# A change to a kernel

A Trainium2 kernel in raw Bass. Each change is traced through the code before it is run; then its result is given, and at the end why.

## The inputs

From the reference program:

~~~python
kernel_name = 'mk_xattn_ffn_d2_seqx_r2_65d3b3'
~~~

The reference program's inputs, by name, type and shape:

~~~text
x: float32 [16, 100, 512]
ctx_1024: float32 [16, 722, 512]
mask_BxS2_bf0: bool [16, 722]
mask_BxS2_bk1: bool [16, 722]
L0_xattn_wq: float32 [512, 512]
L0_xattn_wk: float32 [512, 512]
L0_xattn_wv: float32 [512, 512]
L0_xattn_wo: float32 [512, 512]
L0_xattn_bo: float32 [512]
L0_ffn_norm_w: float32 [512]
L0_ffn_gate_w: float32 [8, 512]
L0_ffn_gate_b: float32 [8]
L0_ffn_mlp1_w: float32 [8, 1024, 512]
L0_ffn_mlp1_b: float32 [8, 1024]
L0_ffn_mlp2_w: float32 [8, 512, 512]
L0_ffn_mlp2_b: float32 [8, 512]
L1_xattn_U_w: float32 [512, 512]
L1_xattn_D_param: float32 [1, 512]
L1_ffn_wg: float32 [512, 8]
L1_ffn_W1: float32 [8, 512, 2048]
L1_ffn_b1: float32 [8, 2048]
L1_ffn_W2: float32 [8, 2048, 512]
L1_ffn_b2: float32 [8, 512]
~~~

## The kernel

This version passes the check below. Parts that the changes do not touch are left out, as marked.

~~~python
from contextlib import ExitStack
import numpy as np
import concourse.bass as bass
from concourse import mybir
F32 = mybir.dt.float32
F32R = mybir.dt.float32r
I32 = mybir.dt.int32
U8 = mybir.dt.uint8
ALU = mybir.AluOpType
ACT = mybir.ActivationFunctionType
AX = mybir.AxisListType
P = 128
BATCH, Q, D = 16, 100, 512
KEYS = 722
KH = KEYS // 2
KTILES = -(-KEYS // P)
KLAST = KEYS - (KTILES - 1) * P
DC = D // P
HEADS, HD = 16, 32
HPC = P // HD
TOKENS = BATCH * Q
GROUPS = 4
GT = TOKENS // GROUPS
BPG = BATCH // GROUPS
# ... lines 25 to 27 left out
BLK = 256
# ... lines 29 to 43 left out
        self.eng, self.sem, self.value = eng, sem, 0
# ... lines 45 to 48 left out
class Scope(ExitStack):
# ... lines 50 to 57 left out
    def sb(self, name, shape, dt=F32):
        return self.enter_context(self.nc.sbuf_tensor(f"{self.stage}_{name}", shape, dt))
    def ps(self, name, shape, dt=F32):
        return self.enter_context(self.nc.psum_tensor(f"{self.stage}_{name}", shape, dt))
    def sem(self, name):
        self.signals.append(self.nc.alloc_semaphore(f"{self.stage}_{name}"))
        return self.signals[-1]
    def sems(self, name, n):
        return [self.sem(f"{name}{i}") for i in range(n)]
def load_constants(nc, io, k):
    with Scope(nc, "const") as s:
# ... lines 69 to 71 left out
        with nc.Block() as block:
# ... lines 73 to 77 left out
            def _(pool):
# ... lines 79 to 83 left out
                step(pool.affine_select(out=k.before[:, :], in_=k.ones[:, :], compare_op=ALU.is_gt, fill=0.0,
# ... lines 85 to 130 left out
def high(act, dst, src, func=ACT.Copy):
    return act.activation(dst, src, func)
def low(eng, dst, src, upper):
    return eng.tensor_tensor(dst, src, upper.bitcast(F32), ALU.subtract)
# ... lines 135 to 137 left out
def norm_and_project(nc, io, k, name, weight, w_parts, out, steps, source=None, cleared=()):
    with Scope(nc, name) as s:
# ... lines 140 to 145 left out
        whole = s.sb("whole", [P, 2, GT])
# ... lines 147 to 149 left out
        w_loaded, w_h_ready, w_l_ready = s.sem("w_loaded"), s.sem("w_h_ready"), s.sem("w_l_ready")
# ... lines 151 to 155 left out
        proj_done, acc_free = s.sem("proj_done"), s.sem("acc_free")
        part_h_ready, part_l_ready = s.sem("part_h_ready"), s.sem("part_l_ready")
        out_stored = s.sem("out_stored")
        with nc.Block() as block:
            @block.sync
            def _(sp):
                for g in range(GROUPS):
                    at = slice(g * BPG, (g + 1) * BPG)
                    if source is not None:
                        sp.dma_start(k.x[:, at, :], source[:, at, :]).then_inc(x_loaded[g], 16)
# ... lines 166 to 170 left out
                for dst in cleared:
                    flat = dst.rearrange("(p r) d -> p (r d)", p=P)
                    for at in range(0, flat.shape[1], width):
                        sp.dma_start(flat[:, at:at + width], zeros[:, :]).then_inc(zeros_stored, 16)
# ... lines 175 to 184 left out
            def _(pool):
# ... lines 186 to 188 left out
                low(pool, w_parts[1][:, :, :], w[:, :, :], w_parts[0][:, :, :]).then_inc(w_l_ready, 1)
            @block.vector
            def _(dve):
                step = Chain(dve, own)
                dve.sem_inc(turned_free, 2)
                if source is not None:
# ... lines 195 to 206 left out
                def lower_rows(b, half):
                    dve.wait_ge(rows_h_ready, b + 1)
                    at = bass.ds(b * Q, Q)
                    low(dve, rows_l[:, :, at], turned[:, half, 0:DC * Q].rearrange("p (c q) -> p c q", c=DC),
                        rows_h[:, :, at]).then_inc(turned_free, 1)
# ... lines 212 to 215 left out
                dve.sem_inc(acc_free, DC)
                dve.sem_inc(part_l_ready, 2)
                def take(g, m):
                    dve.wait_ge(proj_done, g * DC + (m + 1))
                    dve.wait_ge(part_l_ready, g * DC + (m + 1))
                    steps(dve, whole[:, m % 2, :], acc[:, m, 0:GT], m).then_inc(acc_free, 1)
                def lower_out(g, m):
                    dve.wait_ge(part_h_ready, g * DC + (m + 1))
                    at = bass.ds(g * GT, GT)
                    low(dve, parts[1][:, m, at], whole[:, m % 2, :], parts[0][:, m, at]).then_inc(part_l_ready, 1)
# ... lines 226 to 242 left out
            def _(act):
                def upper_rows(b, half):
                    act.wait_ge(turn_done, b + 3)
                    high(act, rows_h[:, :, bass.ds(b * Q, Q)],
                         turned[:, half, 0:DC * Q].rearrange("p (c q) -> p c q", c=DC)).then_inc(rows_h_ready, 1)
                def group(g, more):
                    for m in range(DC):
# ... lines 250 to 252 left out
                        high(act, parts[0][:, m, bass.ds(g * GT, GT)], whole[:, m % 2, :]).then_inc(part_h_ready, 1)
                def upper_weights():
                    act.wait_ge(w_loaded, 16)
                    high(act, w_parts[0][:, :, :], w[:, :, :]).then_inc(w_h_ready, 1)
                if source is not None:
# ... lines 258 to 260 left out
                if source is None:
# ... lines 262 to 268 left out
            def _(pe):
                def turn(b, half):
                    pe.wait_ge(norm_done, b + 1)
                    pe.wait_ge(turned_free, b + 1)
                    for c in range(DC):
                        mm = pe.transpose(turned[:, half, c * Q:(c + 1) * Q],
                                          rows[:, half, c * P:(c + 1) * P], k.ident[0:Q, 0:Q])
                    mm.then_inc(turn_done, 1)
                def group(g, more):
                    pe.wait_ge(turned_free, 2 + BPG + g * BPG)
                    for m in range(DC):
                        if more:
                            turn((g + 1) * BPG + m, m % 2)
                        pe.wait_ge(acc_free, g * DC + (m + 1))
                        for c in range(DC):
                            cols, at = slice(m * P, (m + 1) * P), bass.ds(g * GT, GT)
                            mm = times(pe, acc[:, m, 0:GT], [part[:, c, cols] for part in w_parts],
                                       (rows_h[:, c, at], rows_l[:, c, at]), c == 0, c == DC - 1)
                        mm.then_inc(proj_done, 1)
                pe.sem_inc(turn_done, 2)
                for b in range(BPG):
                    turn(b, b % 2)
                pe.wait_ge(w_l_ready, 1)
                with pe.Fori(0, GROUPS - 1) as g:
                    group(g, True)
                group(GROUPS - 1, False)
def row(t, b):
    return t[:, bass.ds(b, 1), :].rearrange("p a d -> p (a d)")
def first_attention(nc, io, k):
    SIDES = ((0, KEYS // 2 + 1), (KEYS // 2 + 1, KEYS // 2 - 1))
    N = SIDES[0][1]
    TRIPLE = 3 * HD
    K_CHUNKS = 2 * DC
    CHUNKS = K_CHUNKS + KTILES
    FIRST = 2
    assert CHUNKS + FIRST <= HEADS
    PER = CHUNKS + 1
    PAIR = 2 * HPC
    order = [("k", 0, 0), ("k", 1, 0), ("k", 0, 1), ("k", 1, 1)] + [("v", t, 0) for t in range(KTILES)] + \
# ... lines 308 to 314 stand in the diff
        wo = s.sb("wo", [P, DC, D])
        bo = s.sb("bo", [Q, D])
# ... lines 317 to 322 stand in the diff
        neg_max = s.sb("neg_max", [Q, 2])
        total = s.sb("total", [Q, 2])
        inv_total = s.sb("inv_total", [Q, 2])
        probs = s.sb("probs", [Q, 2, KEYS])
        probs_t = s.sb("probs_t", [P, 2, KTILES, Q])
        out_t = s.sb("out_t", [P, DC, Q])
        x = s.sb("x", [Q, 2, D])
        scores = s.ps("scores", [P, 2, 2, D])
        turned = s.ps("turned", [P, 2, D])
        heads_out = s.ps("heads_out", [P, D])
        proj = s.ps("proj", [P, D])
        wk_loaded, wv_loaded, wo_loaded, w_h_ready, w_l_ready = (
# ... lines 335 to 340 stand in the diff
        turn_done, probs_t_ready, values_done = s.sem("turn_done"), s.sem("probs_t_ready"), s.sem("values_done")
        out_t_ready, prepared_psum = s.sem("out_t_ready"), s.sem("prepared_psum")
        x_loaded, x_stored = s.sems("x_loaded", 2), s.sems("x_stored", 2)
        summed = s.sem("summed")
        bo_added, x_added = s.sem("bo_added"), s.sem("x_added")
        PACKED = 16 * 3 * HPC
        def index(b, c):
            return CHUNKS + PER * b + c
        def k_index(c):
            return c if c < K_CHUNKS // 2 else c - KTILES
        def bank(n, c):
            return heads_out if n is None and c % 2 else proj
        def side_keys(side):
            return slice(SIDES[side][0], sum(SIDES[side]))
        def scores_of(h):
            return scores[0:Q, h % 2, :, :].rearrange("p s n -> p (s n)")[:, 2:2 * D]\
                .rearrange("p (s n) -> p s n", s=2)[:, :, 0:N - 1]
        with nc.Block() as block:
            @block.sync
            def _(sp):
                def load_ctx(b):
                    sp.dma_start(ctx_t[:, :, :], io["ctx_t"][bass.ds(b, 1)].rearrange("a p c n -> p (a c) n"))\
                      .then_inc(ctx_loaded, 16)
                def load_q(b, half):
                    for group, part in enumerate(PARTS[0]):
                        for j in range(HPC):
                            dst = q_pack[group * HD:(group + 1) * HD, half, :, :].bitcast(F32)\
                                .rearrange("p (m j) q -> p j m q", j=HPC)[:, j, :, :]
                            sp.dma_start(dst, io["q_parts"][part, j * HD:(j + 1) * HD, :, bass.ds(b * Q, Q)])\
                              .then_inc(q_loaded[half], 16)
                def pack(pair):
                    for j in range(HPC):
                        for group, part in enumerate(PARTS[1]):
                            dst = k_pack[group * HD:(group + 1) * HD, pair * PAIR:(pair + 1) * PAIR, :].bitcast(F32)\
                                .rearrange("p (m j) n -> p j m n", j=HPC)[:, j, :, :]
                            sp.dma_start(dst, keys[part][j * HD:(j + 1) * HD, :, :].bitcast(F32))\
                              .then_inc(packed[pair], 16)
                def load_x(b, half):
                    sp.dma_start(x[:, half, :], row(io["x"], b)).then_inc(x_loaded[half], 16)
                sp.dma_start(vals[:, 0, 0:DC, :], io["wk"]).then_inc(wk_loaded, 16)
                load_ctx(0)
                sp.dma_start(vals[:, 1, 0:DC, :], io["wv"]).then_inc(wv_loaded, 16)
                load_q(0, 0)
                load_q(1, 1)
                sp.dma_start(wo[:, :, :], io["wo"]).then_inc(wo_loaded, 16)
                sp.dma_start(bo[:, :], io["bo"].partition_broadcast(Q)).then_inc(wo_loaded, 16)
                load_x(0, 0)
                load_x(1, 1)
                sp.wait_ge(ctx_l_ready, 2)
                load_ctx(1)
# ... lines 391 to 397 stand in the diff
                        sp.wait_ge(ctx_l_ready, 2 * b + 4)
# ... lines 399 to 405 stand in the diff
                    sp.wait_ge(x_added, b + 1)
                    sp.dma_start(row(io["x1"], b), x[:, half, :]).then_inc(x_stored[half], 16)
                    if after:
                        sp.wait_ge(x_stored[half], 16 * i + 16)
                        load_x(b + 2, half)
                with sp.Fori(0, BATCH // 2 - 1) as i:
                    for half in range(2):
                        batch(2 * i + half, i, half, True, True)
                batch(BATCH - 2, BATCH // 2 - 1, 0, True, False)
                batch(BATCH - 1, BATCH // 2 - 1, 1, False, False)
                for half in range(2):
                    sp.wait_ge(x_stored[half], 16 * (BATCH // 2))
            @block.gpsimd
            def _(pool):
                def split_side(b, side):
                    pool.wait_ge(ctx_h_ready, 2 * b + (side + 1))
                    at = side_keys(side)
                    low(pool, ctx_l[:, :, at], ctx_t[:, :, at], ctx_h[:, :, at]).then_inc(ctx_l_ready, 1)
                def add_bo(i, half):
                    pool.wait_ge(x_loaded[half], 16 * i + 16)
                    pool.tensor_tensor(x[:, half, :], x[:, half, :], bo[:, :], ALU.add).then_inc(bo_added, 1)
                for side in range(2):
                    split_side(0, side)
                pool.wait_ge(wo_loaded, 32)
                add_bo(0, 0)
                for side in range(2):
                    split_side(1, side)
                add_bo(0, 1)
                with pool.Fori(0, BATCH // 2 - 1) as i:
                    for half in range(2):
                        for side in range(2):
                            split_side(2 * i + (half + 2), side)
                        add_bo(i + 1, half)
                pool.wait_ge(bo_added, BATCH)
            @block.tensor
            def _(pe):
                def make_chunk(n, c, half):
                    kind, m, side = order[c]
                    out = bank(n, c)
                    if n is not None:
                        pe.wait_ge(bank_free, index(n, c) + 1)
                    elif c:
                        pe.wait_ge(bank_free, c)
                    if kind == "k":
                        w = SIDES[side][1]
                        for d in range(DC):
                            mm = times(pe, out[:, 0:w], [part[:, d, m * P:(m + 1) * P] for part in wk],
                                       [part[:, d, side_keys(side)] for part in (ctx_h, ctx_l)], d == 0, d == DC - 1)
                    else:
                        w = P if m < KTILES - 1 else KLAST
# ... lines 456 to 458 left out
                    mm.then_inc(proj_done, 1)
                def make_scores(g, h, half):
                    pe.matmul(scores[0:Q, h % 2, 0, 2:2 + N], q_pack[:, half, h, :], k_pack[:, h, 0:N],
                              start=True, stop=True)
                    pe.matmul(scores[0:Q, h % 2, 1, 0:N], q_pack[:, half, h, :], k_pack[:, h, KEYS - N:KEYS],
                              start=True, stop=True).then_inc(scores_done, 1)
                def turn(g, h):
                    pe.wait_ge(probs_ready, g + 1)
                    pe.wait_ge(probs_t_ready, g + 1)
                    for t in range(KTILES):
                        n = P if t < KTILES - 1 else KLAST
# ... lines 470 to 472 left out
                def times_values(g, h, half):
                    pe.wait_ge(probs_t_ready, g + 2)
                    m, j = divmod(h, HPC)
                    for t in range(KTILES):
                        n = P if t < KTILES - 1 else KLAST
                        mm = pe.matmul(heads_out[HD * j:HD * (j + 1), m * Q:(m + 1) * Q],
                                       vals[0:n, half, t, h * HD:(h + 1) * HD], probs_t[0:n, h % 2, t, :],
                                       start=(t == 0), stop=(t == KTILES - 1), tile_position=(0, HD * j))
                    mm.then_inc(values_done, 1)
                def project_out(b, n):
                    pe.wait_ge(out_t_ready, b + 2)
                    pe.wait_ge(bank_free, n + 1)
                    for c in range(DC):
                        mm = pe.matmul(proj[0:Q, :], out_t[:, c, :], wo[:, c, :], start=(c == 0), stop=(c == DC - 1))
                    mm.then_inc(proj_done, 1)
                def step(b, i, h, half, more):
                    g = b * HEADS + h
                    if h <= HEADS - 2:
                        if h + 1 == PAIR:
                            pe.wait_ge(packed[1], PACKED * b + PACKED)
                        pe.wait_ge(exp_done, g)
                        make_scores(g + 1, h + 1, half)
                    elif more:
                        if h == HEADS - 1:
                            pe.wait_ge(packed[0], PACKED * b + 2 * PACKED)
                            pe.wait_ge(q_loaded[1 - half], (16 * 3 * HPC) * (i + half) + 16 * 3 * HPC)
                        pe.wait_ge(exp_done, g)
                        make_scores(g + 1, h + 1 - HEADS, 1 - half)
                    if more and FIRST <= h < FIRST + CHUNKS:
                        c = h - FIRST
# ... lines 503 to 505 left out
                def finish_step(b, h, half, more):
                    g = b * HEADS + h
                    if h < HEADS or more:
                        turn(g, h % HEADS)
# ... lines 510 to 512 left out
                def batch(b, i, half, more):
                    for h in range(FIRST, HEADS + 1):
                        step(b, i, h, half, more)
                        finish_step(b, h, half, more)
                    if more:
                        step(b + 1, None, 1, 1 - half, more)
                        project_out(b, index(b, CHUNKS))
                        finish_step(b + 1, 1, 1 - half, True)
                    else:
                        project_out(b, index(b, 0))
                pe.sem_inc(turn_done, 2)
                pe.sem_inc(values_done, 2)
                pe.wait_ge(prepared_psum, 1)
                pe.wait_ge(w_l_ready, 1)
                pe.wait_ge(ctx_l_ready, 1)
                for c in range(CHUNKS):
                    if c == 2:
                        pe.wait_ge(ctx_l_ready, 2)
                    if c == K_CHUNKS // 2:
                        pe.wait_ge(w_l_ready, 2)
                    make_chunk(None, c, 0)
                pe.wait_ge(packed[0], PACKED)
                pe.wait_ge(q_loaded[0], 16 * 3 * HPC)
                pe.wait_ge(wo_loaded, 32)
                make_scores(0, 0, 0)
                make_scores(1, 1, 0)
                turn(0, 0)
                pe.wait_ge(bank_free, 1 + CHUNKS)
                step(0, None, 1, 0, True)
                finish_step(0, 1, 0, True)
                with pe.Fori(0, BATCH // 2 - 1) as i:
                    for half in range(2):
                        batch(2 * i + half, i, half, True)
                batch(BATCH - 2, BATCH // 2 - 1, 0, True)
                batch(BATCH - 1, BATCH // 2 - 1, 1, False)
            @block.scalar
            def _(act):
                def take_chunk(n, c, b_k, half):
                    kind, m, side = order[c]
                    if kind == "v" and n is None:
                        return
                    act.wait_ge(proj_done, (index(n, c) if n is not None else c) + 1)
                    if kind == "k":
                        pair = m // 2
                        if n is not None and m % 2 == 0 and side == 0:
                            act.wait_ge(packed[1 - pair], PACKED * n + (PACKED if pair == 0 else 2 * PACKED))
                        elif m == 2 and side == 0:
                            act.wait_ge(packed[0], PACKED)
                        high(act, keys[0][:, m % 2, side_keys(side)], bank(n, c)[:, 0:SIDES[side][1]])\
                            .then_inc(k_h_ready, 1)
                    else:
                        w = P if m < KTILES - 1 else KLAST
                        act.activation(vals[0:w, half, m, :], proj[0:w, :], ACT.Copy).then_inc(bank_free, 1)
                def exponentials(g, h):
                    act.wait_ge(max_ready, g + 1)
                    act.wait_ge(turn_done, g + 1)
                    act.activation(probs[:, h % 2, :].rearrange("p (s n) -> p s n", s=2), scores_of(h),
                                   ACT.Exp, bias=neg_max[:, h % 2:h % 2 + 1],
                                   accum_out=total[:, h % 2:h % 2 + 1]).then_inc(exp_done, 1)
                def copy_turned(g, h):
                    act.wait_ge(turn_done, g + 3)
                    act.wait_ge(values_done, g + 1)
                    act.activation(probs_t[:, h % 2, :, :].rearrange("p (s t) q -> p s (t q)", s=2),
                                   turned[:, :, 0:3 * Q], ACT.Copy).then_inc(probs_t_ready, 1)
                def split_side(b, side):
                    act.wait_ge(ctx_loaded, 16 * b + 16)
                    at = side_keys(side)
                    high(act, ctx_h[:, :, at], ctx_t[:, :, at]).then_inc(ctx_h_ready, 1)
                def step(b, h, half, more, after):
                    if h <= HEADS - 2 or more:
                        exponentials(b * HEADS + (h + 1), (h + 1) % HEADS)
                    if more and FIRST <= h < FIRST + CHUNKS:
                        take_chunk(b, h - FIRST, b * K_CHUNKS + K_CHUNKS, 1 - half)
                    if h < HEADS or more:
                        copy_turned(b * HEADS + h, h % HEADS)
                    if after and h - FIRST == side_free[0]:
                        act.wait_ge(proj_done, index(b, side_free[0]))
                        split_side(b + 2, 0)
                def batch(b, half, more, after):
                    for h in range(FIRST, HEADS + 1):
                        step(b, h, half, more, after)
                    if more:
                        step(b + 1, 1, 1 - half, True, False)
                    if after:
                        act.wait_ge(proj_done, index(b, side_free[1]))
                        split_side(b + 2, 1)
                act.wait_ge(wk_loaded, 16)
                high(act, wk[0][:, :, :], vals[:, 0, 0:DC, :]).then_inc(w_h_ready, 1)
                for side in range(2):
                    split_side(0, side)
                act.wait_ge(wv_loaded, 16)
# ... lines 604 to 614 stand in the diff
                    for half in range(2):
                        batch(2 * i + half, half, True, True)
                batch(BATCH - 2, 0, True, False)
                batch(BATCH - 1, 1, False, False)
            @block.vector
            def _(dve):
                def maximum(g, h):
                    dve.wait_ge(scores_done, g + 1)
                    dve.tensor_reduce(neg_max[:, h % 2:h % 2 + 1], scores_of(h), AX.XY, ALU.max,
                                      negate=True).then_inc(max_ready, 1)
                def divide(g, h):
                    one = slice(h % 2, h % 2 + 1)
                    dve.wait_ge(exp_done, g + 1)
                    dve.reciprocal(inv_total[:, one], total[:, one]).then_inc(inv_done, 1)
                    dve.wait_ge(inv_done, g + 1)
                    dve.tensor_scalar(probs[:, h % 2, :], probs[:, h % 2, :], inv_total[:, one], None,
                                      ALU.mult).then_inc(probs_ready, 1)
                def take_chunk(n, c, half):
# ... lines 633 to 642 stand in the diff
                        dve.tensor_copy(vals[0:w, half, m, :], bank(n, c)[0:w, :]).then_inc(bank_free, 1)
                def step(b, h, half, more):
                    g = b * HEADS + h
                    turns, scored = h < HEADS or more, h <= HEADS - 2 or more
                    if turns and h == HEADS:
                        divide(g, h % HEADS)
                    if scored:
                        maximum(g + 1, (h + 1) % HEADS)
                    if turns and h < HEADS:
                        divide(g, h % HEADS)
                    if more and FIRST <= h < FIRST + CHUNKS:
                        take_chunk(b, h - FIRST, 1 - half)
                    if h == HEADS:
                        dve.wait_ge(values_done, g + 2)
                        dve.tensor_copy(out_t[:, :, :], heads_out[:, 0:DC * Q].rearrange("p (c q) -> p c q", c=DC))\
                           .then_inc(out_t_ready, 1)
                def add_output(b, n, half):
                    dve.wait_ge(proj_done, n + 1)
                    dve.wait_ge(bo_added, b + 1)
                    dve.tensor_tensor(x[:, half, :], proj[0:Q, :], x[:, half, :], ALU.add).then_inc(summed, 1)
                    dve.wait_ge(summed, b + 1)
                    dve.sem_inc(bank_free, 1)
                    row_stats(dve, k, b, x[:, half, :]).then_inc(x_added, 1)
                def batch(b, half, more):
                    for h in range(FIRST, HEADS + 1):
                        step(b, h, half, more)
                    if more:
                        step(b + 1, 1, 1 - half, True)
                    add_output(b, index(b, CHUNKS if more else 0), half)
                dve.sem_inc(bank_free, 1)
                dve.sem_inc(probs_t_ready, 1)
                dve.sem_inc(out_t_ready, 1)
                dve.memset(turned[:, :, :], 0.0).then_inc(prepared_psum, 1)
                for i, w in enumerate((wk, wv)):
                    dve.wait_ge(w_h_ready, i + 1)
                    low(dve, w[1][:, :, :], vals[:, i, 0:DC, :], w[0][:, :, :]).then_inc(w_l_ready, 1)
                for c in range(CHUNKS):
                    if c == K_CHUNKS // 2:
                        dve.wait_ge(w_l_ready, 2)
                    take_chunk(None, c, 0)
                maximum(0, 0)
                maximum(1, 1)
                divide(0, 0)
                step(0, 1, 0, True)
                with dve.Fori(0, BATCH // 2 - 1) as i:
                    for half in range(2):
                        batch(2 * i + half, half, True)
                batch(BATCH - 2, 0, True)
                batch(BATCH - 1, 1, False)
                dve.wait_ge(x_added, BATCH)
def norm_and_route(nc, io, k, name, h_all, logits, gate, rms, source=None):
    with Scope(nc, name) as s:
        n = NormBuffers(s)
        w = s.sb("w", [P, DC, E])
        rows = s.sb("rows", [Q, 2, D])
        h = s.sb("h", [Q, 2, D]) if rms else rows
        weight = s.sb("weight", [Q, D])
        rows_t = s.sb("rows_t", [P, 2, DC, Q])
        turned = s.ps("turned", [P, 2, D])
        acc = s.ps("acc", [P, 2, D])
        w_loaded, own = s.sem("w_loaded"), s.sem("own")
        root_ask, root_done = s.sem("root_ask"), s.sem("root_done")
        norm_done, h_done, turn_done = s.sem("norm_done"), s.sem("h_done"), s.sem("turn_done")
        turned_out, logits_done, logits_out, kept = (
            s.sem("turned_out"), s.sem("logits_done"), s.sem("logits_out"), s.sem("kept"))
        x_added = s.sem("x_added")
        x_loaded = s.sems("x_loaded", GROUPS)
        with nc.Block() as block:
            @block.sync
            def _(sp):
                if source is not None:
                    for g in range(GROUPS):
                        at = slice(g * BPG, (g + 1) * BPG)
                        sp.dma_start(k.x[:, at, :], source[:, at, :]).then_inc(x_loaded[g], 16)
                sp.dma_start(w[:, :, :], io[gate]).then_inc(w_loaded, 16)
                sp.dma_start(weight[:, :], io["norm_w"].partition_broadcast(Q)).then_inc(w_loaded, 16)
            @block.vector
            def _(dve):
# ... lines 721 to 730 left out
                dve.sem_inc(logits_out, 2)
# ... lines 732 to 745 left out
                for g in range(GROUPS):
                    if source is not None:
# ... lines 748 to 759 left out
            def _(pool):
                if not rms:
                    return
                pool.sem_inc(x_added, 2)
# ... lines 764 to 770 left out
            def _(act):
# ... lines 772 to 776 left out
                act.sem_inc(turned_out, 2)
                act.sem_inc(kept, 2)
                with act.Fori(0, BATCH // 2) as i:
                    for half in range(2):
                        b = 2 * i + half
                        act.wait_ge(h_done if rms else norm_done, b + 1)
                        act.activation(row(h_all, b), h[:, half, :], ACT.Copy).then_inc(kept, 1)
                        act.wait_ge(turn_done, b + 3)
                        act.wait_ge(logits_done, b + 1)
                        act.activation(rows_t[:, half, :, :],
                                       turned[:, half, 0:DC * Q].rearrange("p (c q) -> p c q", c=DC),
                                       ACT.Copy).then_inc(turned_out, 1)
                act.wait_ge(kept, 2 + BATCH)
            @block.tensor
            def _(pe):
                pe.sem_inc(turn_done, 2)
                pe.sem_inc(logits_done, 2)
# ... lines 794 to 828 left out
def route(nc, io, k, r, name, top, bias):
    with Scope(nc, name) as s:
# ... lines 831 to 836 left out
        both = s.sb("both", [Q, BATCH, E])
        earlier = s.sb("earlier", [Q, BATCH + 1, E])
# ... lines 839 to 852 left out
        with nc.Block() as block:
            @block.sync
            def _(sp):
                if bias is not None:
# ... lines 857 to 861 left out
            def _(pe):
                pe.wait_ge(hot_ready, 1)
                flat = both[:, :, :].rearrange("p b e -> p (b e)")
                before = earlier[:, 0:BATCH, :].rearrange("p b e -> p (b e)")
                pe.matmul(rank[0:Q, 0:BATCH * E], k.before[0:Q, 0:Q], flat, start=True, stop=False)
                pe.matmul(rank[0:Q, 0:BATCH * E], k.ones[0:Q, 0:Q], before, start=False, stop=True)
# ... lines 868 to 877 left out
            def _(dve):
                step = Chain(dve, own)
                if bias is not None:
# ... lines 881 to 971 left out
def gather_outputs(nc, k, r, name, top, outputs, out):
    with Scope(nc, name) as s:
# ... lines 974 to 976 left out
        with nc.Block() as block:
# ... lines 978 to 985 left out
            def _(dve):
                step = Chain(dve, own)
                for b in range(BATCH):
# ... lines 989 to 996 left out
                    if out is None:
# ... lines 998 to 1000 left out
                if out is None:
                    dve.wait_ge(stats_done, BATCH)
            if out is not None:
# ... lines 1004 to 1009 left out
def second_attention(nc, io, k, wu):
    SIDES = ((0, KEYS // 2 + 1), (KEYS // 2 + 1, KEYS // 2 - 1))
    assert all(n % 2 == 0 for _, n in SIDES)
# ... lines 1013 to 1015 left out
    with Scope(nc, "xattn1") as s:
# ... lines 1017 to 1020 left out
        ctx = s.sb("ctx", [P, KTILES, D])
        ctx_h, ctx_l = (s.sb(n, [P, KTILES, D], F32R) for n in ("ctx_h", "ctx_l"))
# ... lines 1023 to 1027 left out
        probs_h, probs_l = (s.sb(n, [P, KTILES, Q], F32R) for n in ("probs_h", "probs_l"))
# ... lines 1029 to 1051 left out
        def chunk(c):
            side, m = divmod(c, DC)
            return side, m, slice(SIDES[side][0], sum(SIDES[side]))
        with nc.Block() as block:
            @block.sync
            def _(sp):
# ... lines 1058 to 1061 left out
                def load(b):
                    wait(sp, ctx_l_ready, b)
                    rows = io["ctx"][bass.ds(b, 1)].rearrange("a n d -> (a n) d")
                    sp.dma_start(ctx[:, 0:KTILES - 1, :],
                                 rows[0:KEYS - KLAST, :].rearrange("(t p) d -> p t d", p=P)).then_inc(ctx_loaded, 16)
                    sp.dma_start(ctx[0:KLAST, KTILES - 1, :], rows[KEYS - KLAST:KEYS, :]).then_inc(ctx_loaded, 16)
# ... lines 1068 to 1088 left out
            def _(pe):
                def step(b, half, now, next_, after):
                    for c in range(CHUNKS if next_ else 0):
                        side, m, keys = chunk(c)
# ... lines 1093 to 1095 left out
                        for d in range(DC):
                            mm = times(pe, hid[:, c % 2, 0:SIDES[side][1]], [w[:, d, m * P:(m + 1) * P] for w in wu],
                                       (ctx_t_h[:, d, keys], ctx_t_l[:, d, keys]), d == 0, d == DC - 1)
# ... lines 1099 to 1101 left out
                    if now:
# ... lines 1103 to 1107 left out
                        for t in range(KTILES):
                            n = P if t < KTILES - 1 else KLAST
                            mm = times(pe, mixed[0:Q, :], (probs_h[0:n, t, :], probs_l[0:n, t, :]),
                                       (ctx_h[0:n, t, :], ctx_l[0:n, t, :]), t == 0, t == KTILES - 1)
                        mm.then_inc(mixed_done, 1)
                    if next_:
# ... lines 1114 to 1116 left out
                        for side, (at, n) in enumerate(SIDES):
                            for d in range(DC):
                                mm = times(pe, scores[0:Q, side, 0:n], [part[:, 1 - half, d, :] for part in up],
                                           (uq_h[:, d, at:at + n], uq_l[:, d, at:at + n]), d == 0, d == DC - 1)
                        mm.then_inc(scores_done, 1)
                def turn(b):
                    pe.wait_ge(exp_done, b + 1)
                    wait(pe, probs_l_ready, b)
                    for t in range(KTILES):
                        n = P if t < KTILES - 1 else KLAST
# ... lines 1127 to 1132 left out
            def _(pool):
                def step(b, half, now, next_, after):
# ... lines 1135 to 1137 left out
                    low(pool, ctx_l[:, :, :], ctx[:, :, :], ctx_h[:, :, :]).then_inc(ctx_l_ready, 1)
# ... lines 1139 to 1141 left out
            def split_side(b, side, eng, make, loaded, ready):
                keys = slice(SIDES[side][0], sum(SIDES[side]))
                eng.wait_ge(*loaded)
                wait(eng, uq_done, CHUNKS * b + ((side + 1) * DC - CHUNKS))
                make(keys).then_inc(ready, 1)
            @block.scalar
            def _(act):
                def upper_side(b, half, side):
                    split_side(b, side, act, lambda keys: high(act, ctx_t_h[:, :, keys], ctx_t[:, half, :, keys]),
                               (ctx_t_loaded[half], raw_count(b, half)), ctx_t_h_ready)
                def step(b, half, now, next_, after):
                    for c in range(CHUNKS if next_ else 0):
                        side, m, keys = chunk(c)
                        act.wait_ge(uq_done, CHUNKS * b + (CHUNKS + c + 1))
                        high(act, uq_h[:, m, keys], hid[:, c % 2, 0:SIDES[side][1]], ACT.Relu).then_inc(uq_h_ready, 1)
                        if c == 0 and now:
                            exponentials(b)
# ... lines 1159 to 1162 left out
                    if now and not next_:
                        exponentials(b)
                        upper_probs(b)
                    if next_:
                        wait(act, mixed_done, b + 1)
                        act.wait_ge(ctx_loaded, 32 * b + 64)
                        high(act, ctx_h[:, :, :], ctx[:, :, :]).then_inc(ctx_h_ready, 1)
                def exponentials(b):
                    act.wait_ge(own, OWN * b + 3)
                    act.activation(probs[:, :], masked[:, :], ACT.Exp, bias=neg_peak[:, :],
                                   accum_out=total[:, :]).then_inc(exp_done, 1)
                def upper_probs(b):
                    act.wait_ge(turn_done, b + 1)
                    high(act, probs_h[:, :, :].rearrange("p (s t) q -> p s (t q)", s=2), turned[:, :, 0:3 * Q])\
# ... lines 1177 to 1182 left out
            def _(dve):
                def lower_side(b, half, side):
                    split_side(b, side, dve, lambda keys: low(dve, ctx_t_l[:, :, keys], ctx_t[:, half, :, keys], ctx_t_h[:, :, keys]),
                               (ctx_t_h_ready, 2 * b + (side + 1)), ctx_t_l_ready)
                def lower_probs(b):
                    dve.wait_ge(probs_h_ready, b + 1)
                    low(dve, probs_l[:, :, :].rearrange("p (s t) q -> p s (t q)", s=2), turned[:, :, 0:3 * Q],
                        probs_h[:, :, :].rearrange("p (s t) q -> p s (t q)", s=2)).then_inc(probs_l_ready, 1)
                    dve.reciprocal(inv_total[:, :], total[:, :]).then_inc(own, 1)
                def step(b, half, now, next_, after):
                    for c in range(CHUNKS if next_ else 0):
                        side, m, keys = chunk(c)
                        dve.wait_ge(uq_h_ready, CHUNKS * b + (CHUNKS + c + 1))
                        dve.scalar_tensor_tensor(uq_l[:, m, keys], hid[:, c % 2, 0:SIDES[side][1]], 0.0,
                                                 uq_h[:, m, keys].bitcast(F32), ALU.max, ALU.subtract)\
# ... lines 1198 to 1209 left out
                    if next_:
# ... lines 1211 to 1214 left out
                        for side, (at, n) in enumerate(SIDES):
                            ins = dve.tensor_tensor(masked[:, at:at + n], scores[0:Q, side, 0:n], hide[:, at:at + n], ALU.add)
# ... lines 1217 to 1224 left out
                dve.sem_inc(uq_l_ready, 2)
                dve.memset(turned[:, :, :], 0.0).then_inc(prepared, 1)
                dve.memset(ctx[:, KTILES - 1, :], 0.0).then_inc(prepared, 1)
# ... lines 1228 to 1233 left out
def experts(nc, io, ident, name, blocks, gated, block_expert):
# ... lines 1235 to 1243 left out
    with Scope(nc, name) as s:
# ... lines 1245 to 1274 left out
        def each_ahead(j, last, do):
            for c in range(CH):
                nj, nc_ = ahead(j, c)
                if not (last and nj is not j):
                    do(nj, nc_)
        with nc.Block() as block:
# ... lines 1281 to 1301 left out
            def _(pe):
# ... lines 1303 to 1339 left out
                pe.sem_inc(chunk_done, RING)
                pe.sem_inc(turn_done, 1)
# ... lines 1342 to 1345 left out
            def make_lower(eng, j, c):
                eng.wait_ge(upper_ready[c % RING], used(j, c))
                low(eng, lower[:, c % RING, :], raw[:, c % RING, :], upper[:, c % RING, :])\
                    .then_inc(lower_ready[c % RING], 1)
            @block.gpsimd
            def _(pool):
# ... lines 1352 to 1354 left out
                for c in POOLS:
                    pool.sem_inc(lower_ready[c], 1)
# ... lines 1357 to 1362 left out
            def _(act):
                def make_upper(j, c):
                    act.wait_ge(raw_loaded[c % RING], 16 * used(j, c))
                    act.wait_ge(chunk_done, j * CH + (c + 1))
                    high(act, upper[:, c % RING, :], raw[:, c % RING, :]).then_inc(upper_ready[c % RING], 1)
                def copy_turned(j):
                    act.wait_ge(turn_done, j + 2)
                    high(act, rows_h[:, :, :], turned[:, :, :]).then_inc(rows_h_ready, 1)
                def chunk_of(j, c, last):
# ... lines 1372 to 1374 left out
                    elif c < PAIRS:
# ... lines 1376 to 1383 left out
                    if not (last and nj is not j) and not urgent:
                        make_upper(nj, nc_)
                    if c < PAIRS and gated:
                        act.wait_ge(act_made, j * PAIRS + (c + 1))
                        high(act, act_h[:, c, :], act_f[:, c % 2, 0:BLK]).then_inc(act_h_ready, 1)
                    if not (last and nj is not j) and urgent:
# ... lines 1390 to 1400 left out
                act.sem_inc(stored, 16)
# ... lines 1402 to 1411 left out
            def _(dve):
# ... lines 1413 to 1415 left out
                def split_turned(j):
                    dve.wait_ge(rows_h_ready, j + 1)
                    low(dve, rows_l[:, :, :], turned[:, :, :], rows_h[:, :, :]).then_inc(rows_l_ready, 1)
                def lower_act(j, c):
                    if gated:
                        whole, upper_part, part = act_f[:, c % 2, 0:BLK], act_h[:, c, :], act_l[:, c, :]
                    else:
                        whole = act_f[:, c % 2, :]
                        upper_part, part = (a[:, 2 * c:2 * c + 2, :].rearrange("p s n -> p (s n)") for a in (act_h, act_l))
                    dve.wait_ge(act_h_ready, j * PAIRS + (c + 1))
                    low(dve, part, whole, upper_part).then_inc(act_ready, 1)
                def block_of(j, last):
                    for c in range(CH):
# ... lines 1429 to 1444 left out
                        elif c < PAIRS:
                            dve.wait_ge(act_made, j * TILES + (2 * c + 2))
                            dve.sem_inc(hidden_free, 1)
# ... lines 1448 to 1452 left out
                        for late in [c - 1, c] if gated and c == PAIRS - 1 else [] if gated and c == PAIRS - 2 else [c]:
                            nj, nc_ = ahead(j, late)
                            if not (last and nj is not j):
# ... lines 1456 to 1466 left out
                for c in range(RING):
                    if c not in POOLS:
                        dve.sem_inc(lower_ready[c], 1)
                dve.sem_inc(rows_l_ready, 1)
                dve.sem_inc(y_ready, 2)
                dve.sem_inc(hidden_free, 4)
                if not gated:
                    dve.sem_inc(act_ready, 2)
# ... lines 1475 to 1482 left out
def build(nc, io, stop=99):
    with ExitStack() as whole:
        def sb(name, shape, dt=F32):
            return whole.enter_context(nc.sbuf_tensor(name, shape, dt))
# ... lines 1487 to 1489 left out
        k.before = sb("before", [P, P])
# ... lines 1491 to 1568 left out
def scratch(nc):
    shapes = {"x1": [Q, BATCH, D], "q_parts": [2, P, DC, TOKENS], "up_parts": [2, P, DC, TOKENS],
              "slots0": [SLOTS0, D], "results0": [SLOTS0, D], "slots1": [SLOTS1 + TOKENS, D], "results1": [SLOTS1, D]}
    return {n: nc.dram_tensor(n, shape, F32, kind="Internal").ap() for n, shape in shapes.items()}
def kernel(**inputs):
# ... lines 1574 to 1577 left out
    io = {n[3:]: nc.dram_tensor(n, v.shape, mybir.dt.from_np(v.dtype), kind="ExternalInput").ap() for n, v in arrays.items()}
    io.update(scratch(nc))
    io["out"] = nc.dram_tensor("out", [BATCH, Q, D], F32, kind="ExternalOutput").ap()
# ... lines 1581 to 1583 left out
~~~

## The check

Each version is built for the chip and then run in the instruction-level simulator with its race detector on. The run must end, and the outputs must be finite and agree with the reference within bounds. A version can fail by a data race, a semaphore race, a deadlock, NaN or inf, wrong values, a read of memory that it has not written, or a refusal by the build. The simulator fills memory that was never written with NaN and refuses most reads of bytes that still belong to an earlier tile.

## Change 1, to the kernel above

~~~diff
--- before.py
+++ after.py
@@ -308,7 +308,7 @@
             [("k", 2, 0), ("k", 3, 0), ("k", 2, 1), ("k", 3, 1)]
     side_free = [12, 14]
     pair_made = [4, 14]
-    pair_packed = [max(made, (i + 1) * PAIR - FIRST - 1) for i, made in enumerate(pair_made)]
+    pair_maximum = [max((i + 1) * PAIR, made + FIRST + 1) for i, made in enumerate(pair_made)]
     PARTS = (0, 1, 0), (0, 0, 1)
     with Scope(nc, "xattn0") as s:
         wk, wv = ([s.sb(f"{n}{i}", [P, DC, D], F32R) for i in range(2)] for n in ("wk", "wv"))
@@ -317,6 +317,7 @@
         ctx_t = s.sb("ctx_t", [P, DC, KEYS])
         ctx_h, ctx_l = (s.sb(n, [P, DC, KEYS], F32R) for n in ("ctx_h", "ctx_l"))
         keys = [s.sb(n, [P, 2, KEYS], F32R) for n in ("keys_h", "keys_l")]
+        k_raw = s.sb("k_raw", [P, N])
         k_pack = s.sb("k_pack", [TRIPLE, HEADS, KEYS], F32R)
         q_pack = s.sb("q_pack", [TRIPLE, 2, HEADS, Q], F32R)
         vals = s.sb("vals", [P, 2, KTILES, D])
@@ -335,6 +336,7 @@
             s.sem("wk_loaded"), s.sem("wv_loaded"), s.sem("wo_loaded"), s.sem("w_h_ready"), s.sem("w_l_ready"))
         ctx_loaded, ctx_h_ready, ctx_l_ready = s.sem("ctx_loaded"), s.sem("ctx_h_ready"), s.sem("ctx_l_ready")
         proj_done, bank_free, k_h_ready = s.sem("proj_done"), s.sem("bank_free"), s.sem("k_h_ready")
+        k_raw_ready, k_l_ready = s.sem("k_raw_ready"), s.sem("k_l_ready")
         packed, q_loaded = s.sems("packed", 2), s.sems("q_loaded", 2)
         scores_done, max_ready = s.sem("scores_done"), s.sem("max_ready")
         exp_done, inv_done, probs_ready = s.sem("exp_done"), s.sem("inv_done"), s.sem("probs_ready")
@@ -391,7 +393,7 @@
                 for pair in range(2):
                     if pair:
                         sp.wait_ge(packed[0], PACKED)
-                    sp.wait_ge(bank_free, pair_made[pair] + 1)
+                    sp.wait_ge(k_l_ready, (pair + 1) * K_CHUNKS // 2)
                     pack(pair)
                 def batch(b, i, half, more, after):
                     if after:
@@ -399,7 +401,7 @@
                         load_ctx(b + 2)
                     if more:
                         for pair in range(2):
-                            sp.wait_ge(bank_free, index(b, pair_packed[pair]) + 1)
+                            sp.wait_ge(max_ready, b * HEADS + (pair_maximum[pair] + 1))
                             pack(pair)
                             if pair and after:
                                 load_q(b + 2, half)
@@ -604,11 +606,11 @@
                 high(act, wv[0][:, :, :], vals[:, 1, 0:DC, :]).then_inc(w_h_ready, 1)
                 for c in range(CHUNKS):
                     take_chunk(None, c, 0, 0)
+                exponentials(0, 0)
+                exponentials(1, 1)
                 for side in range(2):
                     act.wait_ge(proj_done, side_free[side])
                     split_side(1, side)
-                exponentials(0, 0)
-                exponentials(1, 1)
                 copy_turned(0, 0)
                 step(0, 1, 0, True, False)
                 with act.Fori(0, BATCH // 2 - 1) as i:
@@ -633,10 +635,15 @@
                     kind, m, side = order[c]
                     if kind == "k":
                         before = n * K_CHUNKS + K_CHUNKS if n is not None else 0
+                        dve.wait_ge(proj_done, (index(n, c) if n is not None else c) + 1)
+                        dve.tensor_copy(k_raw[:, 0:SIDES[side][1]], bank(n, c)[:, 0:SIDES[side][1]])\
+                           .then_inc(k_raw_ready, 1)
+                        dve.wait_ge(k_raw_ready, before + (k_index(c) + 1))
                         dve.wait_ge(k_h_ready, before + (k_index(c) + 1))
                         at = side_keys(side)
-                        low(dve, keys[1][:, m % 2, at], bank(n, c)[:, 0:SIDES[side][1]], keys[0][:, m % 2, at])\
-                            .then_inc(bank_free, 1)
+                        dve.sem_inc(bank_free, 1)
+                        low(dve, keys[1][:, m % 2, at], k_raw[:, 0:SIDES[side][1]], keys[0][:, m % 2, at])\
+                            .then_inc(k_l_ready, 1)
                     elif n is None:
                         w = P if m < KTILES - 1 else KLAST
                         dve.wait_ge(proj_done, c + 1)
~~~

### Trace

1. The hunks, in order.
- `pair_packed` gives way to `pair_maximum`, a Python list.
- New SBUF tile `k_raw` [P, N], fp32.
- New semaphores `k_raw_ready`, `k_l_ready`.
- SP prologue: the wait before `pack(pair)` moves from `bank_free` to `k_l_ready`; touches `keys`, `k_pack`.
- SP loop: the wait before `pack(pair)` moves from `bank_free` to `max_ready`.
- ACT prologue: `exponentials(0, 0)` and `(1, 1)` move ahead of `split_side(1, side)`; touches `scores`, `probs`, `ctx_h`, `ctx_h_ready`.
- DVE `take_chunk`, kind "k": new wait on `proj_done`, new copy from `bank(n, c)` (`proj` or `heads_out`) into `k_raw`, `bank_free` by `sem_inc`, and `low` reads `k_raw` and increments `k_l_ready`.

2. Constants. KEYS = 722, N = 362, SIDES = ((0, 362), (362, 360)), DC = 4, K_CHUNKS = 8, KTILES = 6, CHUNKS = 14, PER = 15, HPC = 4, PAIR = 8, FIRST = 2, PACKED = 192. `pair_maximum` = [max(8, 7), max(16, 17)] = [8, 17]. In `order`, c = 0..3 and 10..13 are "k", c = 4..9 are "v". `k_raw` adds 362 × 4 = 1448 bytes per partition; the total cannot be formed, since lines are left out.

3. PSUM readers of a "k" chunk, before the change. ACT: `act.wait_ge(proj_done, ... + 1)`, then `high(act, keys[0][...], bank(n, c)[:, 0:SIDES[side][1]]).then_inc(k_h_ready, 1)`. DVE: `dve.wait_ge(k_h_ready, ...)`, then `low` on the same bank. The `k_h_ready` wait put the DVE read after the ACT read had completed.

4. The same readers after the change, first trip, n = None, c = 0. `bank(None, 0)` is `proj`, [P, 512] fp32, one 2 KiB bank on all 128 partitions. PE ends chunk 0 with `mm.then_inc(proj_done, 1)`, so `proj_done` = 1.
- ACT waits `proj_done` ≥ 1 and reads `proj[:, 0:362]`.
- DVE waits `proj_done` ≥ 1 and runs `dve.tensor_copy(k_raw[:, 0:362], proj[:, 0:362])`.
Does anything order these two reads? The DVE line `dve.wait_ge(k_h_ready, before + (k_index(c) + 1))` now stands after the copy. Earlier DVE waits are `w_h_ready` ≥ 1 and ≥ 2, which ACT raises with the weight copies, ahead of its `take_chunk` loop. ACT has no wait on `k_raw_ready`; its other waits in `take_chunk` are on `packed`, and for c = 0, n = None, m = 0 neither branch is taken. Both engines are released by one increment and read the same bank in all four quadrants.

5. Is a pair of reads a fault? The Trainium skill, page "PSUM — Partial Sum Buffer", states that two different engines on one bank and quadrant raise the collision error even when a ScalarE read meets a VectorE read, and that colliding readers mostly get wrong data. So the pair in step 4 is an unordered PSUM bank conflict, at the first chunk of `first_attention`.

6. Other trips. c = 1: `bank(None, 1)` is `heads_out`; DVE has waited `k_h_ready` ≥ 1, which covers only ACT's chunk 0, and both engines read `heads_out[:, 0:360]` on `proj_done` ≥ 2. Middle trip b = 7, c = 10: index = 14 + 105 + 10 = 129, both wait `proj_done` ≥ 130 and read `proj`; DVE's last `k_h_ready` wait was 64 + 4 = 68, one short of this chunk's 69. Last, b = 14, c = 13: index 237, the same shape. The conflict recurs on all 8 × 16 "k" chunks.

7. Release of the bank to PE. `dve.sem_inc(bank_free, 1)` follows the waits on `k_raw_ready` and `k_h_ready`, both raised on completion of the two reads. For n other than None, PE's next write waits `bank_free` ≥ index(n, c) + 1; in the prologue it waits `bank_free` ≥ c, and chunk 0 does not wait. One increment per "k" chunk remains, so the count stays 1 + 14 after the prologue, matching `pe.wait_ge(bank_free, 1 + CHUNKS)`. This edge holds.

8. `k_raw`. The copy writes columns 0:362 or 0:360 and `low` reads the same range after `k_raw_ready` ≥ before + k_index + 1: values 1..8 in the prologue, 9..16 for b = 0, up to 128. No unwritten byte is read. The next chunk's copy overwrites `k_raw` after `low` read it on the same engine, with no wait on `k_l_ready`; in the prologue, chunks 0 to 3 are adjacent, separated only by a `proj_done` wait that does not depend on `low` (PE's chunk 1 needs `bank_free` ≥ 1, preset). That is a second possible race, met later than step 4. Operands: DVE may read PSUM, and `k_raw` and `keys[0]` both start at partition 0.

9. SP prologue. Pair 0 waits `k_l_ready` ≥ (1 × 8) // 2 = 4, pair 1 ≥ 8. `low` number 4 is c = 3 and number 8 is c = 13; each followed a `k_h_ready` wait of the same count. Both halves of `keys` are complete before the pack reads them.

10. SP loop, b = 0. Pair 0 waits `max_ready` ≥ 9, raised by `maximum(8)` in DVE step h = 7. Pair 1 waits ≥ 18, raised by `maximum(17)` in `step(b + 1, 1, ...)`.
- Overwrite of `k_pack`: `maximum(8)` waited `scores_done` ≥ 9, so the matmuls on heads 0..7 are done. `maximum(17)` covers heads 8..15, and the batch's `q_pack` half. Closed.
- Deadlock? Scores 16 need `packed[0]` ≥ 384, which needs only `max_ready` ≥ 9. Scores 17 use head 1, pair 0. `packed[1]` is next awaited by PE at h = 7 of batch 1 and by ACT at c = 0 of batch 1 (≥ 384), both after `maximum(17)`. No cycle. For b = 14 the wait is 224 + 18 = 242 of 256.
- Reads of `keys[1]`: `low` of c = 3 is in DVE step 5, and c = 13 in step 15. No SP wait names `k_l_ready` in the loop; the edge rests on later DVE waits and the completion of a later DVE instruction. The PSUM page calls the VectorE queue strict FIFO, which gives issue order. `low` carries its own semaphore that nobody awaits above 8.

11. ACT reorder. `exponentials(0, 0)` waits `max_ready` ≥ 1 and `turn_done` ≥ 1 (preset 2). Scores 0 need `packed[0]` ≥ 192, `q_loaded[0]`, `wo_loaded` and all 14 chunks, which need `ctx_l_ready` ≥ 2 only. SP issues `load_ctx(1)` before the packs without waiting on it. The splits for batch 1 still precede `copy_turned(0, 0)`; PE's `turn(0, 0)` needs `probs_ready` ≥ 1 and the preset `probs_t_ready`. PE's waits for batch 1 context are in lines left out. No cycle shows in the printed lines.

12. Weighing. The ACT and DVE reads of `proj` at chunk 0 have no order on any schedule, and they come first. The `k_raw` overwrite is possible and later, and is of the same kind. Counts agree and no deadlock appears. The forecast is a failure by a PSUM bank conflict between `high(act, ...)` and the new `tensor_copy`.

Verdict before the run: it fails with a data race (chance of passing: 5 in 100).

### Result

The version failed with a data race.

~~~text
PsumBankConflict: PSUM bank conflict (core 0): Activation READ(xattn0_proj) and the earlier DVE READ(xattn0_proj) both use PSUM bank 7, partitions 0-31, and nothing orders them: the earlier instruction is DVE instruction #98 and engine Activation is only synchronized with DVE instructions through #96.
Prior Instruction I-4104 : DVE TensorCopy wait:S[xattn0_proj_done]>=1 out=[dt.float32@xattn0_k_raw_set:[[362, 128], [1, 362]]] in=[dt.float32@xattn0_proj_set:[[512, 128], [1, 362]]]  update:S[xattn0_k_raw_ready]++1
Current Instruction I-3410 : ACT Activation wait:S[xattn0_proj_done]>=1 out=[dt.float32r@xattn0_keys_h_set:[[1444, 128], [1, 362]]] in=[dt.float32@xattn0_proj_set:[[512, 128], [1, 362]], 0, 1, 0] func=ActivationFunctionType.Copy  update:S[xattn0_k_h_ready]++1
~~~

## Trying a fix

Step 4 found this: ACT I-3410 reads `xattn0_proj` while DVE copy #98 (I-4104) reads it, and Activation knows DVE only through #96. The copy must follow `k_h_ready`. Step 8 left `low` unawaited before `k_raw` reuse; a `k_l_ready` wait supplies that.

~~~diff
--- before.py
+++ after.py
@@ -637,12 +637,13 @@
                         before = n * K_CHUNKS + K_CHUNKS if n is not None else 0
                         dve.wait_ge(proj_done, (index(n, c) if n is not None else c) + 1)
+                        dve.wait_ge(k_h_ready, before + (k_index(c) + 1))
                         dve.tensor_copy(k_raw[:, 0:SIDES[side][1]], bank(n, c)[:, 0:SIDES[side][1]])\
                            .then_inc(k_raw_ready, 1)
                         dve.wait_ge(k_raw_ready, before + (k_index(c) + 1))
-                        dve.wait_ge(k_h_ready, before + (k_index(c) + 1))
                         at = side_keys(side)
                         dve.sem_inc(bank_free, 1)
                         low(dve, keys[1][:, m % 2, at], k_raw[:, 0:SIDES[side][1]], keys[0][:, m % 2, at])\
                             .then_inc(k_l_ready, 1)
+                        dve.wait_ge(k_l_ready, before + (k_index(c) + 1))
                     elif n is None:
                         w = P if m < KTILES - 1 else KLAST
~~~

ACT now finishes reading each bank before DVE copies it, and `bank_free` still follows both reads. Waiting for `low` protects the next copy; each `max_ready` increment that releases a pack comes after the finished `keys[1]` write. The counts run 1 to 128, one increment per chunk, and need nothing later, so no cycle arises. What remains is a hidden fault in the new pack timing or in left-out lines. Chance of passing: 88 in 100.

The patched version passed the check.

The run confirms that the two bank reads are now ordered and that the whole kernel passes; it was not run on a chip. The patch cures the fault. `bank_free` still rises before `low`. What it gives up is a DVE read of the bank beside ACT's, which the bank rule bars anyway, so the bank is again released only after two reads in turn. It also gives up DVE work issued behind an unfinished `low`. The added `k_l_ready` wait was not tested alone. "The copy must follow `k_h_ready`" is too strong: ACT waiting on `k_raw_ready` would also order the pair.

## Why change 1 failed

The rule comes from the Trainium skill, page "PSUM — Partial Sum Buffer": two engines may not access one bank and quadrant at once, reads against reads included. Before the change, `dve.wait_ge(k_h_ready, ...)` preceded DVE's only read of a "k" chunk's bank and protected it; the change put a new read ahead of that wait. On a chip an overlap raises `PSUM_COLLISION` and returns mostly wrong data, so the harm is real.

The trace in hindsight. Steps 4 and 5 decided it and named the pair that the message reports.

Step 6 is false in "`heads_out[:, 0:360]`": `order[1]` is `("k", 1, 0)`, side 0, so the width is 362.

Step 10 is false in "`maximum(17)` in `step(b + 1, 1, ...)`": for b = 0 that step has g = 17 and runs `maximum(18)`; `maximum(17)` runs in step h = 16. Its "needs only `max_ready` ≥ 9" leaves out SP's wait on `ctx_l_ready` ≥ 4, which stands ahead of that pack.

Step 11 rested on left-out PE waits, and the failing run stopped at the first chunk. The patched version keeps the ACT reorder and ran to the end, which bears out its finding of no cycle. The runs leave open the possible later race of step 8: the failing version stopped before it, and the patched version waits on `k_l_ready` after each `low`.

To carry over. When a change adds or moves an access to a PSUM bank that another engine also reads or writes in the same quadrant, check that one access waits, directly or through a chain of waits, for the other to complete. A shared wait on the matmul's semaphore orders both after the producer, not against each other.
